# A change to a kernel

A Trainium2 kernel in Tile. Each change is traced through the code before it is run; then its result is given, and at the end why.

## The inputs

The reference program's inputs, by name, type and shape:

~~~text
x: float32 [128, 64, 256]
adj: float32 [64, 64]
L0_gnn_W1: float32 [512, 256]
L0_gnn_b1: float32 [512]
L0_gnn_g1: float32 [512]
L0_gnn_be1: float32 [512]
L0_gnn_W2: float32 [256, 512]
L0_gnn_b2: float32 [256]
L0_gnn_g2: float32 [256]
L0_gnn_be2: float32 [256]
L1_gnn_Wc: float32 [256, 256]
L1_gnn_bc: float32 [256]
L1_gnn_g1: float32 [256]
L1_gnn_be1: float32 [256]
L1_gnn_Wq: float32 [256, 256]
L1_gnn_Wk: float32 [256, 256]
L1_gnn_Wv: float32 [256, 256]
L1_gnn_Wo: float32 [256, 256]
L1_gnn_bo: float32 [256]
L1_gnn_g2: float32 [256]
L1_gnn_be2: float32 [256]
L1_gnn_W1: float32 [256, 512]
L1_gnn_b1: float32 [512]
L1_gnn_W2: float32 [512, 256]
L1_gnn_b2: float32 [256]
L1_gnn_g3: float32 [256]
L1_gnn_be3: float32 [256]
L2_gnn_Wg0: float32 [256, 256]
L2_gnn_bg0: float32 [256]
L2_gnn_Wg1: float32 [256, 256]
L2_gnn_bg1: float32 [256]
L2_gnn_Wih: float32 [4, 1024, 256]
L2_gnn_Whh: float32 [4, 1024, 256]
L2_gnn_bih: float32 [4, 1024]
L2_gnn_bhh: float32 [4, 1024]
L3_gnn_W: float32 [256, 256]
L3_gnn_a: float32 [512, 1]
~~~

## The kernel

This version passes the check below. Parts that the changes do not touch are left out, as marked.

~~~python
import heapq
from contextlib import ExitStack
import concourse.bass as bass
import concourse.tile as tile
from concourse import mybir
from concourse._compat import with_exitstack
from concourse.masks import make_identity
F32 = mybir.dt.float32
AF = mybir.ActivationFunctionType
ALU = mybir.AluOpType
AX = mybir.AxisListType
PSUM = bass.MemoryType.PSUM
P = 128
B, N, D = 128, 64, 256
NBLK = 16
TB = 512
NT = 4
HID = 512
MS = 4
BIG = 3.0e38
EIG_STEPS = 26
TEMPS = 8
NG = 4
BG = B // NG
EPS = 1e-5
LAG, LAG_T = 0.06, 0.2
MARGIN = {"T": 2.0, "V": 0.5, "S": 0.5}
@with_exitstack
def kernel_body(ctx: ExitStack, tc: tile.TileContext, a: dict, out: bass.AP):
    nc = tc.nc
    V, S, G, T = nc.vector, nc.scalar, nc.gpsimd, nc.tensor
    def bc_mid(ap, n):
        return ap.unsqueeze(1).to_broadcast([ap.shape[0], n, ap.shape[1]])
    def bc_last(ap, n):
        return ap.unsqueeze(2).to_broadcast([ap.shape[0], ap.shape[1], n])
    def tm(s):
        return s.rearrange("p (t d) -> p t d", t=NT)
    def fm(s):
        return s.rearrange("p (c k) -> p c k", c=2)
# ... lines 40 to 44 left out
    class Stock:
        def __init__(self, items):
            self.items, self.free, self.shut = [], [], {}
            self.add(items, 0.0)
        def add(self, items, t, part=None):
            for it in items:
                heapq.heappush(self.free, (t, len(self.items)))
                self.items.append((it, part))
        def take(self):
            return heapq.heappop(self.free)[1]
        def __getitem__(self, j):
            return self.items[j][0]
        def give(self, j, t=None):
            if Clock.task is not None and self is mem:
                Clock.task[5] -= 1
            heapq.heappush(self.free, (Clock.end if t is None else t, j))
        def close(self, part):
            self.shut[part] = sum(1 for _, p in self.items if p == part)
        def withdraw(self, spared):
            for f in sorted(self.free, reverse=True):
                part = self.items[f[1]][1]
                if part in self.shut and spared():
                    self.free.remove(f)
                    heapq.heapify(self.free)
                    self.shut[part] -= 1
    class Stream:
        def __init__(self, width, prio, tasks, urgent=False):
            self.width, self.prio, self.tasks, self.n = width, prio, tasks, 0
            self.urgent = urgent
    done = {}
    def mark(*key):
        done[key] = Clock.end
    def ready(*keys):
        if all(k in done for k in keys):
            return max([0.0] + [done[k] for k in keys])
        return None
    def step(e, us, ps=0, sl=0, waits=True, at=None, tbl=None):
        return (e, us, ps, sl, waits, at, tbl)
    def flow(streams, margin):
# ... lines 84 to 105 left out
            def safe(r, sl):
                left = len(mem.free) - sl
                for short, held, rank in lack:
                    if r is not None and rank == r[0]:
                        short, held = short - sl, held + sl
                    if short > left:
                        return False
                    left += held
                return True
# ... lines 115 to 148 left out
    cp = ctx.enter_context(tc.tile_pool(name="const", bufs=1))
    big = ctx.enter_context(tc.tile_pool(name="big", bufs=1))
    dram = ctx.enter_context(tc.tile_pool(name="dram", bufs=1, space=bass.MemoryType.DRAM))
    psp = ctx.enter_context(tc.tile_pool(name="ps", bufs=1, space=PSUM))
    sm = ctx.enter_context(tc.tile_pool(name="small", bufs=6))
    def ctile(shape, name, pool=cp):
        return pool.tile(shape, F32, tag=name, name=name)
    Xp = [ctile([P, 2, NT * D], f"x{i}", big) for i in range(NBLK // 2)]
    Xs = [Xp[i // 2][:, i % 2, :] for i in range(NBLK)]
    X = [tm(s) for s in Xs]
    Hg = [ctile([P, 4 * NT * D], f"h{g}", big) for g in range(NG)]
    Hs = [Hg[i // 4][:, (i % 4) * NT * D : (i % 4 + 1) * NT * D] for i in range(NBLK)]
    H = [fm(s) for s in Hs]
    hT = [t.rearrange("p (c n b) -> p c n b", c=2, n=N) for t in Hg]
    XD = [dram.tile([P, NT, D], F32, tag=f"xd{i}", name=f"xd{i}") for i in range(NBLK)]
    PS = Stock([ctile([P, NT * D], f"ps{j}", psp) for j in range(4)])
    mem = Stock([ctile([P, NT * D], f"t{j}", big) for j in range(TEMPS)])
    WA = ctile([P, 4, 2 * D], "wA", big)
    WB = ctile([P, 4, 2 * D], "wB", big)
# ... lines 168 to 170 left out
    wp = c0.enter_context(tc.tile_pool(name="w_l0", bufs=1))
    bdA = ctile([P, P], "bdA", wp)
    bdAT = ctile([P, P], "bdAT")
    adj2 = ctile([P, N], "adj2", wp)
    halves = slice(0, N), slice(N, P)
# ... lines 176 to 185 left out
    ident = ctile([P, P], "ident")
# ... lines 187 to 191 left out
    AhT = ctile([P, P], "AhT", wp)
    LnT = ctile([P, P], "LnT")
    def stats(y):
        n = y.shape[1]
        st = sm.tile([P, n, 6], F32, tag="ln_st", name="ln_st")
        mv = sm.tile([P, n, 2], F32, tag="ln_mv", name="ln_mv")
        rs = sm.tile([P, n], F32, tag="ln_rs", name="ln_rs")
        for t in range(n):
            V.bn_stats(st[:, t, :], y[:, t, :])
            V.bn_aggr(mv[:, t, :], st[:, t, :])
        V.tensor_scalar(rs, mv[:, :, 1], EPS, None, ALU.add)
        return mv, rs
    def ln_steps(y):
        yield step("V", 2.45)
        mv, rs = stats(y)
        yield step("G", 1.0)
        G.tensor_tensor(rs, rs, neghalf[:, :NT], ALU.pow)
        yield step("V", 1.9)
        for t in range(NT):
            V.tensor_scalar(
                y[:, t, :], y[:, t, :], mv[:, t, 0:1], rs[:, t : t + 1], ALU.subtract, ALU.mult
            )
    def ln_affine_steps(y, g, b):
        yield step("V", 2.45)
        mv, rs = stats(y)
        yield step("G", 1.0)
        G.tensor_tensor(rs, rs, neghalf[:, :NT], ALU.pow)
        yield step("V", 3.4)
        for t in range(NT):
            V.scalar_tensor_tensor(y[:, t, :], y[:, t, :], mv[:, t, 0:1], g, ALU.subtract, ALU.mult)
            o = b if len(b.shape) == 2 else b[:, t, :]
            dst = y if len(b.shape) == 2 else b
            V.scalar_tensor_tensor(dst[:, t, :], y[:, t, :], rs[:, t : t + 1], o, ALU.mult, ALU.add)
    def ln_steps_act(y):
        n = y.shape[1]
        yield step("V", 0.6 * n)
        mv, rs = stats(y)
        yield step("G", 1.0)
        G.tensor_tensor(rs, rs, neghalf[:, :n], ALU.pow)
        yield step("V", 0.2)
        nm = sm.tile([P, n], F32, tag="ln_nm", name="ln_nm")
        V.scalar_tensor_tensor(nm, mv[:, :, 0], -1.0, rs, ALU.mult, ALU.mult)
        yield step("S", 0.6 * n)
        for t in range(n):
            S.activation(
                y[:, t, :], y[:, t, :], AF.Identity, scale=rs[:, t : t + 1], bias=nm[:, t : t + 1]
            )
    def aggregate(ps, y, mT):
        for c in range(2):
            for t in range(NT):
                T.matmul(
                    ps[:, c, t * P : (t + 1) * P],
                    y[:, t, c * P : (c + 1) * P],
                    mT,
                    start=True,
                    stop=True,
                )
    def to_fm(ps, y):
        for c in range(2):
            for t in range(y.shape[1]):
                T.transpose(ps[:, c, t * P : (t + 1) * P], y[:, t, c * P : (c + 1) * P], ident)
    def to_tm(ps, yT):
        for t in range(ps.shape[1]):
            for c in range(2):
                T.transpose(ps[:, t, c * P : (c + 1) * P], yT[:, c, t * P : (t + 1) * P], ident)
    def mm_fm(ps, w, yT, nk, off=0):
        for c in range(2):
            for k in range(nk):
                T.matmul(
                    ps[:, c, :],
                    w[:, k, (off + c) * P : (off + c + 1) * P],
                    yT[:, k, :],
                    start=(k == 0),
                    stop=(k == nk - 1),
                )
    def mm_tm(ps, yT, w, nk):
        for t in range(NT):
            for k in range(nk):
                T.matmul(
                    ps[:, t, :],
                    yT[:, k, t * P : (t + 1) * P],
                    w[:, k, :],
                    start=(k == 0),
                    stop=(k == nk - 1),
                )
    def by_chunk(ap):
        return ap.rearrange("(k p) m -> p k m", p=P)
    def load_w(pool, name, ap, queue=nc.sync):
        k, m = ap.shape
        w = ctile([P, k // P, m], name, pool)
        queue.dma_start(w, by_chunk(ap))
        return w
    def load_rows(r, aps):
        for j, ap in enumerate(aps):
            nc.sync.dma_start(r[:, j, :], ap.partition_broadcast(P))
    def load_col(pool, name, ap):
        r = ctile(list(ap.shape), name, pool)
        nc.sync.dma_start(r, ap)
        return r
    bn = {}
    with c0:
        ep = c0.enter_context(tc.tile_pool(name="eig", bufs=2))
# ... lines 294 to 316 left out
        def pse(n):
            e_turn[0] ^= 1
            return e_ps[:, e_turn[0], :n]
        def etile(name, n=P, bufs=2):
            return ep.tile([P, n], F32, tag=name, name=name, bufs=bufs)
        Sy = etile("Sy", bufs=1)
        d3 = etile("d3", 2, 1)
        V.scalar_tensor_tensor(Sy, bdA, 1.0, bdAT, ALU.mult, ALU.add, accum_out=d3[:, 0:1])
        tmp = etile("etmp")
        V.scalar_tensor_tensor(tmp, bdA, 1.0, ident, ALU.mult, ALU.mult, accum_out=d3[:, 1:2])
# ... lines 327 to 334 left out
        T.matmul(pa, An, dg, start=True, stop=True)
        V.tensor_scalar(AhT, pa, dinv, None, ALU.mult)
        def eig():
# ... lines 338 to 353 left out
            M = etile("eM")
            V.scalar_tensor_tensor(M, ident, sh, Sy, ALU.mult, ALU.add)
            for _ in range(EIG_STEPS):
# ... lines 357 to 370 left out
                M = etile("eM")
# ... lines 372 to 387 left out
            t_ = etile("etmp")
            V.tensor_scalar(t_, bdAT, 2.0, r_, ALU.mult, ALU.mult)
            V.tensor_tensor(LnT, t_, ident, ALU.subtract)
        def bn_coeffs(name, nch, st, g, be):
            mv = ctile([P, nch, 2], f"{name}mv")
# ... lines 393 to 408 left out
        def first_block(i):
            if i >= len(early):
                yield step("Q", 6.0, sl=1)
                xs = mem.take()
                nc.sync.dma_start(tm(mem[xs]), x_blk[i])
            else:
                xs = early[i]
            yield step("T", 1.8, ps=1, sl=1)
            ps = PS.take()
            ag = mem.take()
            aggregate(fm(PS[ps]), tm(mem[xs]), AhT)
            mem.give(xs)
            yield step("V", 1.25, ps=-1)
            aggT = fm(mem[ag])
            V.tensor_copy(aggT, fm(PS[ps]))
            PS.give(ps)
            for hf in range(2):
                dst = fm(Xs[i]) if hf == 0 else H[i]
                yield step("T", 3.45, ps=1)
                ps = PS.take()
                mm_fm(fm(PS[ps]), W1T, aggT, 2, off=2 * hf)
                if hf:
                    mem.give(ag)
                yield step("S", 1.3, ps=-1, waits=hf == 1)
                for c in range(2):
                    f = 2 * hf + c
                    S.activation(dst[:, c, :], fm(PS[ps])[:, c, :], AF.Identity, bias=cols["b1"][:, f : f + 1])
                PS.give(ps)
                yield step("V", 1.25, waits=hf == 1)
# ... lines 438 to 440 left out
        def second_block(i):
            sc1, sh1 = bn["bn1"]
            src = [(fm(Xs[i]) if f < 2 else H[i])[:, f % 2, :] for f in range(4)]
            yield step("S", 2.8)
            for f in range(4):
                S.activation(src[f], src[f], AF.Relu, scale=sc1[:, f : f + 1], bias=sh1[:, f : f + 1])
            yield step("T", 6.9, ps=1)
            ps = PS.take()
# ... lines 449 to 484 left out
        flow([Stream(6, 0, tasks)], {"T": 2.0})
        PS.give(0)
        Wc, Wq, Wk, Wv = (WA[:, j, :].rearrange("p (k m) -> p k m", k=2) for j in range(4))
        W1 = WB[:, 0:2, :]
        W2 = WB[:, 2:4, :].rearrange("p j (k m) -> p (j k) m", k=2)
        for k, w in zip(("Wc", "Wq", "Wk", "Wv", "Wo", "W1", "W2"), (Wc, Wq, Wk, Wv, Wo, W1, W2)):
            nc.sync.dma_start(w, by_chunk(a[f"L1_gnn_{k}"]))
        names = ("bc", "g1", "be1", "bo", "g2", "b2", "g3", "be3")
        load_rows(rows, [a[f"L1_gnn_{k}"] for k in names])
        row = {k: bc_mid(rows[:, j, :], NT) for j, k in enumerate(names)}
        b1c = load_col(cp, "l1b1", a["L1_gnn_b1"])
        g2c = ctile([P, 2], "g2c")
        be2c = ctile([P, 2], "be2c")
        nc.sync.dma_start(g2c, a["L1_gnn_g2"].rearrange("(c p) -> p c", p=P))
        nc.sync.dma_start(be2c, a["L1_gnn_be2"].rearrange("(c p) -> p c", p=P))
        rb2 = rows[:, names.index("b2"), :]
        be2 = ctile([P, D], "be2", wp)
        nc.sync.dma_start(be2, a["L1_gnn_be2"].partition_broadcast(P))
        V.tensor_tensor(rb2, rb2, be2, ALU.add)
    sc2, sh2 = bn["bn2"]
    Wv_par = Wv.rearrange("p k (u r e) -> p k r u e", u=2, r=2)
    def end_block(i):
        x = X[i]
        yield step("Q", 6.0, sl=1)
        xin = mem.take()
        nc.sync.dma_start(tm(mem[xin]), x_blk[i])
        yield step("S", 1.4)
        for c in range(2):
            S.activation(
                H[i][:, c, :], H[i][:, c, :], AF.Identity, scale=sc2[:, c : c + 1], bias=sh2[:, c : c + 1]
            )
        yield step("T", 0.9, ps=1)
        ps = PS.take()
        to_tm(tm(PS[ps]), H[i])
        mark("h", i)
        yield step("V", 1.25, ps=-1)
        V.tensor_tensor(x, tm(PS[ps]), tm(mem[xin]), ALU.add)
        PS.give(ps)
        mem.give(xin)
        yield from ln_steps_act(x)
        mark("end", i)
    def block(i):
        x = X[i]
        mark("begun", i)
        yield step("T", 1.8, ps=1, sl=1)
        ps = PS.take()
        s_xp = mem.take()
        aggregate(fm(PS[ps]), x, LnT)
        yield step("S", 1.05, ps=-1)
        S.copy(mem[s_xp], PS[ps])
        PS.give(ps)
        yield step("T", 3.45, ps=1, sl=1)
        ps = PS.take()
        s_y = mem.take()
        mm_tm(tm(PS[ps]), fm(mem[s_xp]), Wc, 2)
        mem.give(s_xp)
        yield step("V", 1.25, ps=-1)
        y = tm(mem[s_y])
        V.tensor_tensor(y, tm(PS[ps]), row["bc"], ALU.add)
        PS.give(ps)
        yield from ln_affine_steps(y, rows[:, names.index("g1"), :], rows[:, names.index("be1"), :])
        yield step("V", 1.25)
        V.scalar_tensor_tensor(y, y, 0.0, x, ALU.max, ALU.add)
        yield step("T", 0.9, ps=1, sl=1)
        ps = PS.take()
        s_x1 = mem.take()
        to_fm(fm(PS[ps]), y)
        yield step("S", 1.05, ps=-1)
        x1T = fm(mem[s_x1])
        S.copy(mem[s_x1], PS[ps])
        PS.give(ps)
        qk = []
        for w in (Wq, Wk):
            yield step("T", 3.45, ps=1, sl=1)
            ps = PS.take()
            qk.append(mem.take())
            mm_fm(fm(PS[ps]), w, x1T, 2)
            yield step("S", 1.05, ps=-1, waits=False)
            if w is Wq:
                S.activation(mem[qk[-1]], PS[ps], AF.Copy, scale=0.125)
            else:
                S.copy(mem[qk[-1]], PS[ps])
            PS.give(ps)
        qT, kT = fm(mem[qk[0]]), fm(mem[qk[1]])
        yield step("T", 3.6, ps=1, sl=1)
        ps = PS.take()
        s_v = mem.take()
        pv = PS[ps].rearrange("p (b u e) -> p b u e", b=8, u=2)
        for b in range(8):
            for r in range(2):
                for k in range(2):
# ... lines 576 to 581 left out
                    )
        mem.give(s_x1)
        yield step("S", 1.05, ps=-1, waits=False)
        v = mem[s_v].rearrange("p (b u e) -> p b u e", b=8, u=2)
        S.copy(mem[s_v], PS[ps])
        PS.give(ps)
        yield step("G", 2.4, waits=False)
        G.tensor_tensor(y, y, row["bo"], ALU.add)
        yield step("T", 1.8, ps=1, sl=1)
        ps = PS.take()
        s_e = mem.take()
        pq = PS[ps].rearrange("p (r g m) -> p r g m", r=2, g=8)
        for b in range(8):
            t, s = b // 2, b % 2
            for u in range(2):
                for r in range(2):
                    T.matmul(
                        pq[s * N : (s + 1) * N, r, 2 * t + u, :],
                        qT[r * N : (r + 1) * N, u, b * N : (b + 1) * N],
                        kT[r * N : (r + 1) * N, u, b * N : (b + 1) * N],
                        start=True,
                        stop=True,
                    )
        for j in qk:
            mem.give(j)
        yield step("V", 1.4, ps=-1)
        e = mem[s_e].rearrange("p (g r m) -> p g r m", g=8, r=2)
        em = mem[s_e].rearrange("p (h m) -> p h m", h=16)
        for r in range(2):
            V.tensor_tensor(e[:, :, r, :], pq[:, r, :, :], bc_mid(cap1, 8), ALU.min)
        PS.give(ps)
        yield step("V", 2.5)
        mx = sm.tile([P, 16], F32, tag="mx", name="mx")
        V.reduce_max(mx, em, axis=AX.X)
# ... lines 616 to 618 left out
        yield step("V", 1.5)
        sums = sm.tile([P, 16], F32, tag="sums", name="sums")
        V.reduce_sum(sums, em, axis=AX.X)
        V.reciprocal(sums, sums)
        yield step("G", 1.9)
        G.tensor_tensor(em, em, bc_last(sums, N), ALU.mult)
        yield step("T", 0.9, ps=1, sl=1)
        ps = PS.take()
        s_a = mem.take()
        pt = PS[ps].rearrange("p (g m) -> p g m", g=8)
        for g in range(8):
            T.transpose(pt[:, g, :], e[:, g, :, :].rearrange("p r m -> p (r m)"), ident)
        mem.give(s_e)
        yield step("S", 1.05, ps=-1)
        aT = mem[s_a].rearrange("p (g m) -> p g m", g=8)
        S.copy(mem[s_a], PS[ps])
        PS.give(ps)
        yield step("T", 2.0, ps=1, sl=1)
        ps = PS.take()
        s_o = mem.take()
        po = fm(PS[ps])
        for b in range(8):
            t, s = b // 2, b % 2
            for u in range(2):
                for r in range(2):
                    T.matmul(
                        po[r * N : (r + 1) * N, u, b * N : (b + 1) * N],
                        v[r * N : (r + 1) * N, b, u, :],
                        aT[r * N : (r + 1) * N, 2 * t + u, s * N : (s + 1) * N],
                        start=True,
                        stop=True,
                    )
        mem.give(s_v)
        mem.give(s_a)
        yield step("S", 1.05, ps=-1)
        S.copy(mem[s_o], PS[ps])
        PS.give(ps)
        yield step("T", 3.45, ps=1)
        ps = PS.take()
        mm_tm(tm(PS[ps]), fm(mem[s_o]), Wo, 2)
        mem.give(s_o)
        yield step("V", 1.25, ps=-1)
        V.tensor_tensor(y, tm(PS[ps]), y, ALU.add)
        PS.give(ps)
        yield from ln_steps(y)
        yield step("T", 0.9, ps=1, sl=1)
        ps = PS.take()
        s_x2 = mem.take()
        to_fm(fm(PS[ps]), y)
        yield step("S", 1.4, ps=-1)
        x2T = fm(mem[s_x2])
        for c in range(2):
            S.activation(
                x2T[:, c, :], fm(PS[ps])[:, c, :], AF.Identity, scale=g2c[:, c : c + 1], bias=be2c[:, c : c + 1]
            )
        PS.give(ps)
        yield step("G", 4.7, waits=False)
        G.tensor_tensor(y, y, row["g2"], ALU.mult)
        G.tensor_tensor(y, y, row["b2"], ALU.add)
        gs = []
        for hf in range(2):
            yield step("T", 3.45, ps=1, sl=1)
            ps = PS.take()
            gs.append(mem.take())
            mm_fm(fm(PS[ps]), W1, x2T, 2, off=2 * hf)
            if hf:
                mem.give(s_x2)
            yield step("S", 1.4, ps=-1, waits=hf == 1, tbl="gelu")
            for c in range(2):
                f = 2 * hf + c
                S.activation(
                    fm(mem[gs[hf]])[:, c, :], fm(PS[ps])[:, c, :], AF.Gelu, bias=b1c[:, f : f + 1]
                )
            PS.give(ps)
# ... lines 693 to 695 left out
        ps = PS.take()
        for t in range(NT):
            for k in range(4):
                T.matmul(
                    tm(PS[ps])[:, t, :],
                    fm(mem[gs[k // 2]])[:, k % 2, t * P : (t + 1) * P],
                    W2[:, k, :],
# ... lines 703 to 714 left out
    gw = ctx.enter_context(tc.tile_pool(name="w_gcn", bufs=1))
    WL = {1: (ctile([P, 2, 4 * D], "wL", gw),)}
# ... lines 717 to 739 left out
        ps = PS.take()
# ... lines 741 to 750 left out
    def score_columns():
        yield step("Q", 4.0, sl=1)
        s = mem.take()
        WT = mem[s][:, : 2 * D].rearrange("p (k m) -> p k m", k=2)
        nc.sync.dma_start(WT, by_chunk(a["L3_gnn_WT"]))
        yield step("T", 1.5, ps=1)
        ps = PS.take()
# ... lines 758 to 773 left out
    def hT_block(i):
        return hT[i // 4][:, :, :, (i % 4) * 8 : (i % 4) * 8 + 8]
    def lstm(p, n, parts, x_of, out_of):
        us = n * 1.68e-3
        v_us, g_us, s_us = (0.05 + n * r for r in (1.25e-3, 2.3e-3, 1.15e-3))
        def bias(g, c):
            return bl[:, p - 1, 2 * g + c : 2 * g + c + 1]
        def of(sl):
            return mem[sl][:, : 2 * n].rearrange("p (c k) -> p c k", c=2)
        def spread(ap, q):
            m, shape = parts[q]
            ap = ap[..., m]
            if len(ap.shape) == 2:
                return ap.rearrange("p (w b) -> p w b", w=shape)
            return ap.rearrange("p c (w b) -> p c w b", w=shape)
        def products(pair, ps=1, sl=1):
# ... lines 790 to 804 left out
        def gates(pair, t, ps, sl):
            t = yield step("S", 0.1 + n * 2.5e-3, ps=-1, at=t, waits=False, tbl="sigmoid")
            for j, (g, c) in enumerate(pair):
                S.activation(of(sl)[:, j], fm(PS[ps])[:, j, :n], AF.Tanh if g == 2 else AF.Sigmoid, bias=bias(g, c))
            PS.give(ps)
            return t, sl
        def last_h(c, o, th):
            for q in range(len(parts)):
                out_of(q, c, spread(o, q), spread(th, q))
# ... lines 814 to 850 left out
        def product(g, name, y, dst, first=False):
            for k in range(2):
                T.matmul(
                    dst, WS[p][name](k, g), y[:, k], start=first and k == 0, stop=k == 1, skip_group_check=not first
                )
        def shaped(ap):
            d = " ".join("pc"[: len(ap.shape) - 1])
            return ap.rearrange(f"{d} (w b) -> {d} w b", w=parts[0][1])
# ... lines 859 to 874 left out
            def places(g):
                v = PS[tiles[g]].rearrange("p (j k) -> p j k", j=4)[:, :, :hn]
                return v, mem[act[g]][:, : 2 * n].rearrange("p (j k) -> p j k", j=4)
            def stage1(g):
                t = yield step("T", 2 * us, ps=1, sl=1, at=lambda: sums_at(p, t_1), waits=False)
                tiles[g], act[g] = PS.take(), mem.take()
                v, y = places(g)
                product(g, "A11", x_u, shaped(v[:, 0, :]), first=True)
                product(g, "S1", T1, v[:, 3, :], first=True)
                at[g, "a"] = yield step("S", copy_us, at=t - us, waits=False)
                S.copy(y[:, 0, :], v[:, 0, :])
                at[g, "e"] = yield step("S", copy_us, at=t, waits=False)
                S.copy(y[:, 3, :], v[:, 3, :])
            def differences():
                yield step("V", two_us, at=h_at, waits=False)
                V.tensor_tensor(T2, h_v, T1, ALU.subtract)
                t_h.append((yield step("V", two_us, at=h_at, waits=False)))
                V.tensor_tensor(shaped(T3), shaped(h_v), x_v, ALU.subtract)
                t_h.append((yield step("G", g_us, at=t_h[1], waits=False)))
                G.tensor_tensor(T4, h_u, T2, ALU.subtract)
            def stage2(g):
                v, y = places(g)
                yield step("T", us, at=h_at, waits=False)
                product(g, "A12", h_u, v[:, 2, :])
                yield step("T", us, at=max(h_at, at[g, "e"]), waits=False)
                product(g, "S4", h_v, v[:, 3, :])
                t = yield step("T", us, at=max(t_h[1], at[g, "a"]), waits=False)
                product(g, "S2", T2, v[:, 0, :])
                at[g] = yield step("V", half_us, at=t, waits=False)
                V.tensor_copy(y[:, 1, :], v[:, 0, :])
            def stage3(g):
                v, y = places(g)
                t = yield step("T", us, at=at[g], waits=False)
                product(g, "S3", T3, v[:, 0, :])
                at[g, "0"] = yield step("V", two_us, at=at[g], waits=False)
                V.tensor_tensor(y[:, 0:2, :], v[:, 2:4, :], y[:, 0:2, :], ALU.add)
                at[g] = yield step("V", half_us, at=t, waits=False)
                V.tensor_tensor(y[:, 3, :], v[:, 0, :], y[:, 3, :], ALU.add)
            def stage4(g):
                v, y = places(g)
                f = AF.Tanh if g == 2 else AF.Sigmoid
                t = yield step("T", us, at=max(t_h[2], at[g]), waits=False)
                product(g, "A22", T4, v[:, 0, :])
                yield step("S", 0.1 + n * 1.15e-3, at=at[g, "0"], waits=False, tbl="sigmoid")
                S.activation(of(act[g])[:, 0], of(act[g])[:, 0], f, bias=bias(g, 0))
                yield step("S", copy_us, at=at[g], waits=False, tbl="sigmoid")
                S.activation(y[:, 3, :], y[:, 3, :], f, bias=bias(g, 1))
                at[g] = yield step("S", copy_us, ps=-1, at=t, waits=False, tbl="sigmoid")
                S.activation(y[:, 2, :], v[:, 0, :], f, bias=bias(g, 1))
                PS.give(tiles[g])
# ... lines 925 to 963 left out
    def plain_steps(p, n, us, of, bias, x_of, shaped, last_h, s_cell, s_h, h_at):
        v_us, g_us, s_us = (0.05 + n * r for r in (1.25e-3, 2.3e-3, 1.15e-3))
        for s in range(1, p):
# ... lines 967 to 984 left out
            for c in range(2):
# ... lines 986 to 988 left out
                A, F = of(sa), of(sb)
# ... lines 990 to 1009 left out
            if not last:
                s_h = h_new
            h_at = t
        yield step("V", 0.0, at=h_at, waits=False)
        mem.give(s_cell)
    def gcn_block(i):
        yield step("T", 1.8, ps=1, sl=1)
        ps = PS.take()
        s_a = mem.take()
        aggregate(fm(PS[ps]), X[i], bdAT)
        yield step("Q", 4.0, waits=False)
        nc.sync.dma_start(XD[i], X[i])
        mem.add([Xs[i]], Clock.end, part=("x", i // 2) if i < 8 else None)
        mark("x", i)
        yield step("S", 1.05, ps=-1)
        S.copy(mem[s_a], PS[ps])
        PS.give(ps)
        yield step("T", 3.45, ps=1, sl=1)
        ps = PS.take()
        s_h1 = mem.take()
        mm_tm(tm(PS[ps]), fm(mem[s_a]), Wg0, 2)
        mem.give(s_a)
        yield step("V", 1.25, ps=-1)
        h1 = tm(mem[s_h1])
        V.tensor_tensor(h1, tm(PS[ps]), bc_mid(rb0, NT), ALU.add)
        PS.give(ps)
        yield step("S", 1.05)
        S.activation(mem[s_h1], mem[s_h1], AF.Relu)
        yield step("T", 1.8, ps=1, sl=1)
        ps = PS.take()
        s_a = mem.take()
        aggregate(fm(PS[ps]), h1, bdAT)
        mem.give(s_h1)
        yield step("S", 1.05, ps=-1)
        S.copy(mem[s_a], PS[ps])
        PS.give(ps)
        yield step("T", 3.45, ps=1, sl=1)
        ps = PS.take()
        s_h2 = mem.take()
        mm_fm(fm(PS[ps]), Wg1, fm(mem[s_a]), 2)
        mem.give(s_a)
        yield step("V", 1.4, ps=-1)
        h2 = fm(mem[s_h2])
        for c in range(2):
            V.tensor_tensor(
                h2[:, c, :].rearrange("p (b n) -> p b n", b=8),
                fm(PS[ps])[:, c, :].rearrange("p (b n) -> p b n", b=8),
                bc_mid(rb1[:, c, :], 8),
                ALU.add,
            )
        PS.give(ps)
        t = yield step("S", 1.05)
        S.activation(mem[s_h2], mem[s_h2], AF.Relu)
        def out_of(q, c, o, th):
            V.tensor_tensor(
                hT_block(i)[:, c, :, :].rearrange("p n b -> p b n"), o, th, ALU.mult
            )
        yield step("T", 0.0)
        h2 = h2.rearrange("p c (b n) -> p c b n", b=8)
        yield from lstm(1, TB, [(slice(0, TB), 8)], lambda s, q: h2, out_of)
        yield step("V", 0.0)
        mem.give(s_h2)
        mark("p", 1, i)
    def unit(p, g, w0, nw, b0, nb):
        src = hT[g][:, :, w0 * p : (w0 + nw) * p, b0 : b0 + nb].rearrange("p c (w q) b -> p c w q b", q=p)
        hn = nw * nb // 2
        even = nw % 2 == 0
        parts = [(slice(q * hn, (q + 1) * hn), nw // 2 if even else nw) for q in range(2)]
        if nb < BG:
            parts = [(slice(0, 2 * hn), nw)]
        def half(ap, q):
            if len(parts) == 1:
                return ap
            if even:
                return ap[..., q * nw // 2 : (q + 1) * nw // 2, :]
            return ap[..., q * nb // 2 : (q + 1) * nb // 2]
        def x_of(s, q):
            return half(src[:, :, :, s, :], q)
        def out_of(q, c, o, th):
            V.tensor_tensor(half(src[:, c, :, p - 1, :], q), o, th, ALU.mult)
        yield from lstm(p, nw * nb, parts, x_of, out_of)
        mark("p", p, g, w0, nw, b0, nb)
    def units_of(p, g):
        if p == 4:
            u = [(0, 16, 0, BG)] if g < NG - 1 else [(0, 16, b, BG // 2) for b in (0, BG // 2)]
        else:
            u = [(w, n, 0, BG) for w, n in {2: ((0, 16), (16, 16)), 3: ((0, 12), (12, 9))}[p]]
        return [("p", p, g) + k for k in u]
    WS = {}
    def load_lstm(p, ih, hh):
        WL[p] = ih, hh
        for w, k in ((ih, "Wih"), (hh, "Whh")):
            yield step("Q", 8.0)
            nc.sync.dma_start(w, by_chunk(a[f"L2_gnn_{k}"][p - 1]))
        mark("w", p)
# ... lines 1105 to 1110 left out
        def block(w, c):
            return lambda k, g: w[:, k, g, c, :]
        def whole(w):
            return lambda k, g: w[k][g]
        def gates(ms):
            return ms[0].rearrange("p (g m) -> p g m", m=P) if len(ms) == 1 else None
# ... lines 1117 to 1136 left out
    def sums_at(p, t):
        return None if ("ws", p) not in done else max(t, done[("ws", p)])
    def last_block(i, t0=0, nt=NT):
        yield step("Q", 4.0, sl=1)
        s_x = mem.take()
        x = tm(mem[s_x])[:, :nt, :]
        nc.sync.dma_start(x, XD[i][:, t0 : t0 + nt, :])
        r = nt / NT
        yield step("S", 2.2 * r, sl=1)
        s_h = mem.take()
        hb = fm(mem[s_h])[:, :, : nt * P]
        for c in range(2):
            S.copy(
                hb[:, c, :].rearrange("p (b n) -> p b n", n=N),
                hT_block(i)[:, c, :, 2 * t0 : 2 * (t0 + nt)].rearrange("p n b -> p b n"),
            )
        yield step("T", 0.9 * r, ps=1)
        ps = PS.take()
        px = tm(PS[ps])[:, :nt, :]
        to_tm(px, hb)
        mem.give(s_h)
        mark("read", i)
        yield step("V", 0.1 + 1.2 * r, ps=-1)
        V.tensor_tensor(x, px, x, ALU.add)
        PS.give(ps)
        yield from ln_steps_act(x)
        yield step("T", 0.9 * r, ps=1, sl=1)
        ps = PS.take()
        s_xT = mem.take()
        px = fm(PS[ps])[:, :, : nt * P]
        to_fm(px, x)
        yield step("S", 0.3 + 1.1 * r, ps=-1)
        xT = fm(mem[s_xT])[:, :, : nt * P]
        pairs, into = (ap.rearrange("p c (u e k) -> p c u e k", e=2, k=P) for ap in (px, xT))
        S.copy(into[:, :, :, 0], pairs[:, :, :, 0])
        for h in range(2):
            S.copy(into[:, :, :, 1, halves[1 - h]], pairs[:, :, :, 1, halves[h]])
        PS.give(ps)
        s12 = sm.tile([P, NT, 2], F32, tag="s12", name="s12")
        for t in range(0, nt, 2):
            end = t == nt - 2
            yield step("T", 1.75, ps=1, sl=int(t == 0))
            ps = PS.take()
            pw = fm(PS[ps])
            if t == 0:
                s_w = mem.take()
                Wh = tm(mem[s_w])
            for j in range(2):
                for k in range(2):
                    T.matmul(
                        pw[:, j, : D + 2],
                        xT[:, k, (t + j) * P : (t + j + 1) * P],
                        Wx[:, k, :],
                        start=(k == 0),
                        stop=(k == 1),
                    )
            if end:
                mem.give(s_xT)
            yield step("V", 0.2, waits=end)
            V.tensor_copy(s12[:, t : t + 2, :], pw[:, :, D : D + 2])
            yield step("S", 0.7, ps=-1, waits=False)
            S.copy(Wh[:, t : t + 2, :], pw[:, :, :D])
            PS.give(ps)
        yield step("G", 0.1 + 0.5 * r, sl=1)
        s_e = mem.take()
        e, aT, d = (mem[s_e][:, j * nt * N : (j + 1) * nt * N].rearrange("p (t m) -> p t m", t=nt) for j in range(3))
        G.tensor_tensor(d, bc_mid(unit2, nt), bc_last(s12[:, :nt, 1], N), ALU.mult)
        yield step("T", 0.1 + 0.9 * r, ps=1)
        ps = PS.take()
        pe = PS[ps][:, : nt * N].rearrange("p (t m) -> p t m", t=nt)
        T.matmul(pe, bdones, d, start=True, stop=False)
        T.matmul(pe, ident, bc_last(s12[:, :nt, 0], N), start=False, stop=True)
        yield step("V", 0.3 + 1.2 * r, ps=-1)
        mx = sm.tile([P, NT], F32, tag="mx3", name="mx3")
# ... lines 1211 to 1216 left out
        sums = sm.tile([P, NT], F32, tag="sums3", name="sums3")
# ... lines 1218 to 1223 left out
        ps = PS.take()
        pt = PS[ps][:, : nt * N].rearrange("p (t m) -> p t m", t=nt)
# ... lines 1226 to 1232 left out
        ps = PS.take()
        po = PS[ps].rearrange("p (e u d) -> p e u d", e=2, u=2)
# ... lines 1235 to 1263 left out
    def lend(g):
        mem.add([Hs[i] for i in range(4 * g, 4 * g + 4)], Clock.end, part=("h", g))
    def call(f, *args):
        f(*args)
    def all_of(p):
        return ready(*[k for g in range(NG) for k in units_of(p, g)])
    def closed(g):
        return g < 2 or mem.shut.get(("h", g)) == 0
# ... lines 1272 to 1311 left out
    def pieces(*ws, n=2 * D):
        ws = [w.rearrange("p j m -> p (j m)") for w in ws]
        return [[w[:, j : j + n]] for w in ws for j in range(0, w.shape[1], n)]
    def tiles(j):
        return Xp[j]
    def wide(w):
        return w.rearrange("p (k j) m -> p k (j m)", k=2)
# ... lines 1319 to 1326 left out
    def units_at_end(i):
        b = i % 4 * 8
        return [u for u in units_of(4, i // 4) if u[-2] <= b < u[-2] + u[-1]]
    def last_of(i, *part):
        return (lambda: ready(("wx",), *units_at_end(i)), lambda: last_block(i, *part), 3)
    early = NBLK - NBLK // NG
# ... lines 1333 to 1348 left out
_OUT = ((B, N, D), "float32")
# ... lines 1350 to 1366 left out
def kernel(**inputs):
# ... lines 1368 to 1374 left out
    for name, v in _layout(inputs).items():
        arrays[f"in_{name}_dram"] = v
        args[name] = nc.dram_tensor(
            f"in_{name}_dram", v.shape, _mybir.dt.from_np(v.dtype), kind="ExternalInput"
        ).ap()
    shape, dtype = _OUT
    out = nc.dram_tensor("out_0_dram", shape, _mybir.dt.from_np(_np.dtype(dtype)), kind="ExternalOutput").ap()
# ... lines 1382 to 1386 left out
~~~

## The check

Each version is built for the chip and then run in the instruction-level simulator with its race detector on. The run must end, and the outputs must be finite and agree with the reference within bounds. A version can fail by a data race, a semaphore race, a deadlock, NaN or inf, wrong values, a read of memory that it has not written, or a refusal by the build. The simulator fills memory that was never written with NaN and refuses most reads of bytes that still belong to an earlier tile. Tile gives a tile its slot at its first write; tiles of one tag take their slots in the order in which the code first writes them, while other ready work may be reordered; a deadlock over slots is found when the kernel is built. The race detector takes semaphore waits and drains, with what follows from them, as order. Queue order serves between TensorE's matmuls and transposes, except in the row-tile case below; on another engine it does not order a compute instruction's write after an earlier compute instruction's read, whatever the distance. It also counts as data races, when nothing orders them, two engines on one PSUM bank and 32-partition quadrant, reads included; two matmuls from different row tiles of one tiling mode into one bank and quadrant; and two Pool instructions in which different Q7 cores both read or both write the same 16 partitions, the cores being counted from each operand's start partition. A wait on an engine's compute instruction covers its earlier compute instructions. Most reads of SBUF or PSUM bytes last written under another tensor's name are refused, padding included.

## Change 1, to the kernel above

~~~diff
--- before.py
+++ after.py
@@ -236,24 +236,36 @@
             S.activation(
                 y[:, t, :], y[:, t, :], AF.Identity, scale=rs[:, t : t + 1], bias=nm[:, t : t + 1]
             )
+    def part(ps, s, g):
+        return ps[:, s * TB + g * N : s * TB + (g + 1) * N]
+    def joined(ps, n=2 * NT):
+        return ps.rearrange("p (s g e) -> p g s e", s=2, e=N)[:, :n]
+    def runs(ap):
+        if len(ap.shape) == 2:
+            return ap.rearrange("p (g s e) -> p g s e", s=2, e=N)
+        return ap.rearrange("p t (c s e) -> p (t c) s e", s=2, e=N)
     def aggregate(ps, y, mT):
         for c in range(2):
             for t in range(NT):
-                T.matmul(
-                    ps[:, c, t * P : (t + 1) * P],
-                    y[:, t, c * P : (c + 1) * P],
-                    mT,
-                    start=True,
-                    stop=True,
-                )
+                for s, h in enumerate(halves):
+                    T.matmul(
+                        part(ps, s, c * NT + t),
+                        y[h, t, c * P : (c + 1) * P],
+                        mT[h, h],
+                        start=True,
+                        stop=True,
+                    )
     def to_fm(ps, y):
+        n = y.shape[1]
         for c in range(2):
-            for t in range(y.shape[1]):
-                T.transpose(ps[:, c, t * P : (t + 1) * P], y[:, t, c * P : (c + 1) * P], ident)
+            for t in range(n):
+                for s, h in enumerate(halves):
+                    T.transpose(part(ps, s, c * n + t), y[h, t, c * P : (c + 1) * P], ident[h, h])
     def to_tm(ps, yT):
-        for t in range(ps.shape[1]):
+        for t in range(yT.shape[2] // P):
             for c in range(2):
-                T.transpose(ps[:, t, c * P : (c + 1) * P], yT[:, c, t * P : (t + 1) * P], ident)
+                for s, h in enumerate(halves):
+                    T.transpose(part(ps, s, 2 * t + c), yT[h, c, t * P : (t + 1) * P], ident[h, h])
     def mm_fm(ps, w, yT, nk, off=0):
         for c in range(2):
             for k in range(nk):
@@ -413,14 +425,14 @@
                 nc.sync.dma_start(tm(mem[xs]), x_blk[i])
             else:
                 xs = early[i]
-            yield step("T", 1.8, ps=1, sl=1)
+            yield step("T", 0.95, ps=1, sl=1)
             ps = PS.take()
             ag = mem.take()
-            aggregate(fm(PS[ps]), tm(mem[xs]), AhT)
+            aggregate(PS[ps], tm(mem[xs]), AhT)
             mem.give(xs)
             yield step("V", 1.25, ps=-1)
             aggT = fm(mem[ag])
-            V.tensor_copy(aggT, fm(PS[ps]))
+            V.tensor_copy(runs(mem[ag]), joined(PS[ps]))
             PS.give(ps)
             for hf in range(2):
                 dst = fm(Xs[i]) if hf == 0 else H[i]
@@ -488,7 +500,12 @@
         W1 = WB[:, 0:2, :]
         W2 = WB[:, 2:4, :].rearrange("p j (k m) -> p (j k) m", k=2)
         for k, w in zip(("Wc", "Wq", "Wk", "Wv", "Wo", "W1", "W2"), (Wc, Wq, Wk, Wv, Wo, W1, W2)):
-            nc.sync.dma_start(w, by_chunk(a[f"L1_gnn_{k}"]))
+            src = by_chunk(a[f"L1_gnn_{k}"])
+            if k in ("Wq", "Wk", "Wv"):
+                for m, j in ((slice(0, P), slice(0, P)), (slice(P, P + N), slice(P + N, 2 * P)), (slice(P + N, 2 * P), slice(P, P + N))):
+                    nc.sync.dma_start(w[:, :, m], src[:, :, j])
+            else:
+                nc.sync.dma_start(w, src)
         names = ("bc", "g1", "be1", "bo", "g2", "b2", "g3", "be3")
         load_rows(rows, [a[f"L1_gnn_{k}"] for k in names])
         row = {k: bc_mid(rows[:, j, :], NT) for j, k in enumerate(names)}
@@ -513,12 +530,12 @@
             S.activation(
                 H[i][:, c, :], H[i][:, c, :], AF.Identity, scale=sc2[:, c : c + 1], bias=sh2[:, c : c + 1]
             )
-        yield step("T", 0.9, ps=1)
-        ps = PS.take()
-        to_tm(tm(PS[ps]), H[i])
+        yield step("T", 0.5, ps=1)
+        ps = PS.take()
+        to_tm(PS[ps], H[i])
         mark("h", i)
         yield step("V", 1.25, ps=-1)
-        V.tensor_tensor(x, tm(PS[ps]), tm(mem[xin]), ALU.add)
+        V.tensor_tensor(runs(x), joined(PS[ps]), runs(mem[xin]), ALU.add)
         PS.give(ps)
         mem.give(xin)
         yield from ln_steps_act(x)
@@ -526,12 +543,12 @@
     def block(i):
         x = X[i]
         mark("begun", i)
-        yield step("T", 1.8, ps=1, sl=1)
+        yield step("T", 0.95, ps=1, sl=1)
         ps = PS.take()
         s_xp = mem.take()
-        aggregate(fm(PS[ps]), x, LnT)
+        aggregate(PS[ps], x, LnT)
         yield step("S", 1.05, ps=-1)
-        S.copy(mem[s_xp], PS[ps])
+        S.copy(runs(mem[s_xp]), joined(PS[ps]))
         PS.give(ps)
         yield step("T", 3.45, ps=1, sl=1)
         ps = PS.take()
@@ -545,13 +562,13 @@
         yield from ln_affine_steps(y, rows[:, names.index("g1"), :], rows[:, names.index("be1"), :])
         yield step("V", 1.25)
         V.scalar_tensor_tensor(y, y, 0.0, x, ALU.max, ALU.add)
-        yield step("T", 0.9, ps=1, sl=1)
+        yield step("T", 0.5, ps=1, sl=1)
         ps = PS.take()
         s_x1 = mem.take()
-        to_fm(fm(PS[ps]), y)
+        to_fm(PS[ps], y)
         yield step("S", 1.05, ps=-1)
         x1T = fm(mem[s_x1])
-        S.copy(mem[s_x1], PS[ps])
+        S.copy(runs(mem[s_x1]), joined(PS[ps]))
         PS.give(ps)
         qk = []
         for w in (Wq, Wk):
@@ -591,17 +608,18 @@
         ps = PS.take()
         s_e = mem.take()
         pq = PS[ps].rearrange("p (r g m) -> p r g m", r=2, g=8)
-        for b in range(8):
-            t, s = b // 2, b % 2
+        for t in range(NT):
             for u in range(2):
-                for r in range(2):
-                    T.matmul(
-                        pq[s * N : (s + 1) * N, r, 2 * t + u, :],
-                        qT[r * N : (r + 1) * N, u, b * N : (b + 1) * N],
-                        kT[r * N : (r + 1) * N, u, b * N : (b + 1) * N],
-                        start=True,
-                        stop=True,
-                    )
+                for s in range(2):
+                    b = 2 * t + s
+                    for r in range(2):
+                        T.matmul(
+                            pq[s * N : (s + 1) * N, r, 2 * t + u, :],
+                            qT[r * N : (r + 1) * N, u, b * N : (b + 1) * N],
+                            kT[r * N : (r + 1) * N, u, b * N : (b + 1) * N],
+                            start=True,
+                            stop=True,
+                        )
         for j in qk:
             mem.give(j)
         yield step("V", 1.4, ps=-1)
@@ -622,18 +640,18 @@
         V.reciprocal(sums, sums)
         yield step("G", 1.9)
         G.tensor_tensor(em, em, bc_last(sums, N), ALU.mult)
-        yield step("T", 0.9, ps=1, sl=1)
+        yield step("T", 0.5, ps=1, sl=1)
         ps = PS.take()
         s_a = mem.take()
-        pt = PS[ps].rearrange("p (g m) -> p g m", g=8)
         for g in range(8):
-            T.transpose(pt[:, g, :], e[:, g, :, :].rearrange("p r m -> p (r m)"), ident)
+            for s, h in enumerate(halves):
+                T.transpose(part(PS[ps], s, g), mem[s_e][h, g * P : (g + 1) * P], ident[h, h])
         mem.give(s_e)
         yield step("S", 1.05, ps=-1)
         aT = mem[s_a].rearrange("p (g m) -> p g m", g=8)
-        S.copy(mem[s_a], PS[ps])
-        PS.give(ps)
-        yield step("T", 2.0, ps=1, sl=1)
+        S.copy(runs(mem[s_a]), joined(PS[ps]))
+        PS.give(ps)
+        yield step("T", 1.3, ps=1, sl=1)
         ps = PS.take()
         s_o = mem.take()
         po = fm(PS[ps])
@@ -642,9 +660,9 @@
             for u in range(2):
                 for r in range(2):
                     T.matmul(
-                        po[r * N : (r + 1) * N, u, b * N : (b + 1) * N],
-                        v[r * N : (r + 1) * N, b, u, :],
-                        aT[r * N : (r + 1) * N, 2 * t + u, s * N : (s + 1) * N],
+                        po[halves[r ^ u], u, b * N : (b + 1) * N],
+                        v[halves[r], b, u, :],
+                        aT[halves[r], 2 * t + u, s * N : (s + 1) * N],
                         start=True,
                         stop=True,
                     )
@@ -661,15 +679,19 @@
         V.tensor_tensor(y, tm(PS[ps]), y, ALU.add)
         PS.give(ps)
         yield from ln_steps(y)
-        yield step("T", 0.9, ps=1, sl=1)
+        yield step("T", 0.5, ps=1, sl=1)
         ps = PS.take()
         s_x2 = mem.take()
-        to_fm(fm(PS[ps]), y)
+        to_fm(PS[ps], y)
         yield step("S", 1.4, ps=-1)
         x2T = fm(mem[s_x2])
         for c in range(2):
             S.activation(
-                x2T[:, c, :], fm(PS[ps])[:, c, :], AF.Identity, scale=g2c[:, c : c + 1], bias=be2c[:, c : c + 1]
+                runs(mem[s_x2])[:, c * NT : (c + 1) * NT],
+                joined(PS[ps])[:, c * NT : (c + 1) * NT],
+                AF.Identity,
+                scale=g2c[:, c : c + 1],
+                bias=be2c[:, c : c + 1],
             )
         PS.give(ps)
         yield step("G", 4.7, waits=False)
@@ -1013,16 +1035,16 @@
         yield step("V", 0.0, at=h_at, waits=False)
         mem.give(s_cell)
     def gcn_block(i):
-        yield step("T", 1.8, ps=1, sl=1)
+        yield step("T", 0.95, ps=1, sl=1)
         ps = PS.take()
         s_a = mem.take()
-        aggregate(fm(PS[ps]), X[i], bdAT)
+        aggregate(PS[ps], X[i], bdAT)
         yield step("Q", 4.0, waits=False)
         nc.sync.dma_start(XD[i], X[i])
         mem.add([Xs[i]], Clock.end, part=("x", i // 2) if i < 8 else None)
         mark("x", i)
         yield step("S", 1.05, ps=-1)
-        S.copy(mem[s_a], PS[ps])
+        S.copy(runs(mem[s_a]), joined(PS[ps]))
         PS.give(ps)
         yield step("T", 3.45, ps=1, sl=1)
         ps = PS.take()
@@ -1035,13 +1057,13 @@
         PS.give(ps)
         yield step("S", 1.05)
         S.activation(mem[s_h1], mem[s_h1], AF.Relu)
-        yield step("T", 1.8, ps=1, sl=1)
+        yield step("T", 0.95, ps=1, sl=1)
         ps = PS.take()
         s_a = mem.take()
-        aggregate(fm(PS[ps]), h1, bdAT)
+        aggregate(PS[ps], h1, bdAT)
         mem.give(s_h1)
         yield step("S", 1.05, ps=-1)
-        S.copy(mem[s_a], PS[ps])
+        S.copy(runs(mem[s_a]), joined(PS[ps]))
         PS.give(ps)
         yield step("T", 3.45, ps=1, sl=1)
         ps = PS.take()
@@ -1150,27 +1172,26 @@
                 hb[:, c, :].rearrange("p (b n) -> p b n", n=N),
                 hT_block(i)[:, c, :, 2 * t0 : 2 * (t0 + nt)].rearrange("p n b -> p b n"),
             )
-        yield step("T", 0.9 * r, ps=1)
-        ps = PS.take()
-        px = tm(PS[ps])[:, :nt, :]
-        to_tm(px, hb)
+        yield step("T", 0.5 * r, ps=1)
+        ps = PS.take()
+        to_tm(PS[ps], hb)
         mem.give(s_h)
         mark("read", i)
         yield step("V", 0.1 + 1.2 * r, ps=-1)
-        V.tensor_tensor(x, px, x, ALU.add)
+        V.tensor_tensor(runs(x), joined(PS[ps], 2 * nt), runs(x), ALU.add)
         PS.give(ps)
         yield from ln_steps_act(x)
-        yield step("T", 0.9 * r, ps=1, sl=1)
+        yield step("T", 0.5 * r, ps=1, sl=1)
         ps = PS.take()
         s_xT = mem.take()
-        px = fm(PS[ps])[:, :, : nt * P]
-        to_fm(px, x)
-        yield step("S", 0.3 + 1.1 * r, ps=-1)
-        xT = fm(mem[s_xT])[:, :, : nt * P]
-        pairs, into = (ap.rearrange("p c (u e k) -> p c u e k", e=2, k=P) for ap in (px, xT))
-        S.copy(into[:, :, :, 0], pairs[:, :, :, 0])
-        for h in range(2):
-            S.copy(into[:, :, :, 1, halves[1 - h]], pairs[:, :, :, 1, halves[h]])
+        to_fm(PS[ps], x)
+        yield step("S", 0.2 + 0.95 * r, ps=-1)
+        xT = mem[s_xT][:, : 2 * nt * P]
+        into = xT.rearrange("p (g f e) -> p g f e", f=4, e=N)
+        pairs = joined(PS[ps], 2 * nt).rearrange("p (g f) s e -> p g f s e", f=2)
+        for s, f in enumerate((slice(0, 4, 3), slice(1, 3))):
+            S.copy(into[:, :, f], pairs[:, :, :, s])
+        xT = xT.rearrange("p (c k) -> p c k", c=2)
         PS.give(ps)
         s12 = sm.tile([P, NT, 2], F32, tag="s12", name="s12")
         for t in range(0, nt, 2):
~~~

### Trace

1. Hunks in order.
- New helpers: `part(ps, s, g)` is columns s·512 + g·64 to +64 of a [128, 1024] PSUM tile. `joined` views that tile as p g s e, and `runs` views SBUF as p g s e.
- `aggregate`, `to_fm`, `to_tm`: each 128-row product becomes two 64-row products, half s writing bank s.
- `first_block`, `end_block`, `block`, `gcn_block`: callers pass the flat tile, copies use `runs`/`joined`, and step times shrink.
- Wq, Wk, Wv: three DMAs each, and columns 128:192 and 192:256 trade places.
- Score loop reordered to t, u, s, r.
- The attention transpose is split by halves.
- `po[halves[r ^ u], ...]` replaces `po[r half, ...]`.
- `last_block`: new `xT` layout with two copies.
- No pool, tag or tile shape changes.

2. Banks of the split products. A PS tile is 1024 fp32 per partition, or 4096 bytes, which is two banks. s=0, g=0 is columns 0:64 and s=0, g=7 is 448:512, both in bank 0. s=1, g=0 is 512:576 and s=1, g=7 is 960:1024, both in bank 1. The operands for s=0 start at partition 0 and those for s=1 at partition 64, so row tile 0 writes only bank 0 and row tile 64 only bank 1. The Trainium skill, "PSUM — Partial Sum Buffer", says different row tiles may not reach one bank at once, and this split keeps them apart. Each product has `start=True, stop=True`, or is a transpose, so a bit clear leaves finished columns intact.

3. Values of `aggregate`. Old column t·128 + j of chunk c summed y[k]·mT[k, j] over 128 rows. New column (s, e) sums y[k]·mT[k, s·64+e] over half s only. The two agree if the matrix is block-diagonal.
- `LnT = t_ - ident` with `t_` a per-row scaling of `bdAT`, so it inherits the shape of `bdAT`.
- The writers of `bdA`, `bdAT`, `An` and `dg` are left out.
- A 128-partition tile holds two graphs of N=64 nodes, which requires no mixing across halves.
- Both operands are sliced by the same `h`, so their start partitions match.

4. Layouts. `runs` flat index g·128 + s·64 + e with g = c·4 + t equals c·512 + t·128 + s·64 + e, the `fm` index.
- `to_fm`, g=5, s=1: input `y[64:128, 1, 128:256]`, output [128, 64] at columns 832:896, copied to flat 704:768, which is c=1, t=1, tokens 64:128. Correct.
- `to_tm`: input `yT[h, c, t·128:...]` gives token partitions and features c·128 + s·64 + e. `runs(x)` with `(t c)` = 2t + c addresses t·256 + c·128 + s·64 + e, the same element.
- The x2T activation slices g in 0:4 for c=0 and 4:8 for c=1, matching `g2c[:, c]`.
- Each VectorE op keeps one PSUM input, and its SBUF inputs start at partition 0.

5. Tile reuse. Every `ps{j}` tile is written in one step, evacuated by S or V, then `PS.give`. The next user's matmuls into a bank wait on that read, which waited on the earlier matmuls. Row tile 64 writing bank 0 in a later step is therefore ordered by semaphore after row tile 0's writes. The step times feed only `flow`, which is partly left out.

6. Weight swap. The three DMAs write disjoint columns 0:128, 128:192 and 192:256, which together cover all 256, under the same tile name. Runs are 256 or 512 bytes. Heads are 64 wide (scale 0.125). After the swap, chunk u=1 of qT and kT holds head 3 on partitions 0:64 and head 2 on 64:128. Slot (u, r) is head 2u + (r^u) for both q and k. `Wv_par` splits columns as (u r e), so v slot (u, r) is the same head; the v matmul itself is left out. No q, k or v bias appears in `names`.

7. Scores. For t=0, u=0, s=0: r=0 writes bank 0 partitions 0:64 and r=1 writes bank 1. The bank index is r and the row tile is r on every trip, up to t=3, u=1, b=7. The order changes and the addresses do not.

8. Attention transpose. The input `mem[s_e][h, g·128:(g+1)·128]` is e[h, g, (r m)]. The output has partitions (r m) and columns query n of graph s, and is copied to aT[:, g, s·64 + n], as `aT[halves[r], 2t+u, s·N:...]` reads it.

9. Output matmuls. `po = fm(PS[ps])`, so the bank is u and the row tile is r. Do two row tiles meet in one bank and quadrant?

| u | r | bank | output partitions |
|---|---|---|---|
| 0 | 0 | 0 | 0:64 |
| 0 | 1 | 0 | 64:128 |
| 1 | 0 | 1 | 64:128 |
| 1 | 1 | 1 | 0:64 |

Each bank half has one row tile for all b, so the quadrants are disjoint. Slot (1, 0) is head 3 and lands on partitions 64:128 of chunk 1, features 192:256. Slot (1, 1) is head 2 and lands on features 128:192. `Wo` is loaded unswapped and sees the original order. The tile positions (0, 64) and (64, 0) are of the kind the score loop issues with r ≠ s, and the Trainium skill, "TensorE: Matmul & The Clock Gate", lists 0 and 64 as legal for row and column.

10. `last_block`, first half. With nt below 4, `to_tm` writes g < 2·nt in each bank, since `hb.shape[2] // P` = nt. `joined(PS[ps], 2 * nt)` reads exactly those columns. `runs(x)` on `x[:, :nt]` merges t (step 256) with c (step 128, count 2), which is a uniform step.

11. `last_block`, xT. `to_fm` uses index c·nt + t. For nt=4, `pairs` splits it into g' = 0..3 and f = t mod 2, so g' = 2c + u. The merged slice has step 64 and splits cleanly. The old layout per 256-column pair was [even s0, even s1, odd s1, odd s0].
- s=0: `slice(0, 4, 3)` picks slots 0 and 3, taking even s0 and odd s0.
- s=1: `slice(1, 3)` picks slots 1 and 2, taking even s1 and odd s1.

That reproduces the old order, and all four slots are written. Both sides have shape [128, nt, 2, 64]. For nt=2, `xT` is flat 0:512, g' = c, and the final view has chunk step 256. The matmuls read `xT[:, k, 0:128]` and `128:256`, all written. Both copies are on ScalarE, each reading one bank. An even nt follows from `range(0, nt, 2)` with `end = t == nt - 2`.

12. Access patterns. `joined` has free steps 64, 512, 1 with counts 8, 2, 64. That is three free dimensions, all inside one partition row of the tile, and every column read was written in the same step. The full-tile copies span two banks, with no second engine reading either before `PS.give`.

13. Weighing. No printed line gives a fault. The riskiest new access is the stream of alternating row tiles into one PS tile, closed by `s * TB` in `part`. Next is the crossed `halves[r ^ u]` output, which the column swap balances. The remaining doubt sits in the 64-row transposes at partition 64, the stepped slice `slice(0, 4, 3)` at build, and a new schedule out of `flow`. The version is expected to build, run without a race and match the reference.

Verdict before the run: it passes the check (chance of passing: 77 in 100).

### Result

The version passed the check. It also gave the right result on a Trainium2 chip.

## Why change 1 passed

A near version failed with a data race:

~~~text
PsumBankConflict: PSUM bank conflict (core 0): PE WRITE(ps2_99) and the earlier PE WRITE(ps2_99) both use PSUM bank 5, partitions 0-31, and nothing orders them: the earlier instruction is PE instruction #6760 and engine PE is only synchronized with PE instructions through #6756. PSUM collision: two Tensor Engine matmuls from different row tiles (stationary operands at SBUF partitions 64 and 0, tiling mode 64x128) write the same PSUM bank quadrant (partitions 0-127 and 0-127) without ordering. The PE array runs different row tiles of one tiling mode concurrently; on trn2 this is NRT error 1004 (PSUM_COLLISION) at 4 or more fp32 columns per matmul and silently wrong sums at 1-2 columns.
[cut]
~~~

From that version to this one:

~~~diff
--- before.py
+++ after.py
@@ -256,12 +256,10 @@
                         stop=True,
                     )
-    def to_fm(ps, y, turn=False):
+    def to_fm(ps, y):
         n = y.shape[1]
         for c in range(2):
             for t in range(n):
                 for s, h in enumerate(halves):
-                    T.transpose(
-                        part(ps, s ^ (t % 2) if turn else s, c * n + t), y[h, t, c * P : (c + 1) * P], ident[h, h]
-                    )
+                    T.transpose(part(ps, s, c * n + t), y[h, t, c * P : (c + 1) * P], ident[h, h])
     def to_tm(ps, yT):
         for t in range(yT.shape[2] // P):
@@ -1187,8 +1185,11 @@
         ps = PS.take()
         s_xT = mem.take()
-        to_fm(PS[ps], x, turn=True)
-        yield step("S", 0.1 + 0.95 * r, ps=-1)
+        to_fm(PS[ps], x)
+        yield step("S", 0.2 + 0.95 * r, ps=-1)
         xT = mem[s_xT][:, : 2 * nt * P]
-        S.copy(runs(xT), joined(PS[ps], 2 * nt))
+        into = xT.rearrange("p (g f e) -> p g f e", f=4, e=N)
+        pairs = joined(PS[ps], 2 * nt).rearrange("p (g f) s e -> p g f s e", f=2)
+        for s, f in enumerate((slice(0, 4, 3), slice(1, 3))):
+            S.copy(into[:, :, f], pairs[:, :, :, s])
         xT = xT.rearrange("p (c k) -> p c k", c=2)
         PS.give(ps)
~~~

It holds because every split product keeps one row tile to one bank. `part(ps, s, g)` starts at column `s * TB + g * N` with g from 0 to 7; a bank holds 512 fp32 and `TB = 512`, so operands at partition 0 write the tile's first bank and operands at partition 64 its second. The rule comes from the Trainium skill, "PSUM — Partial Sum Buffer": different row tiles may not reach one bank at once, and measured, such writes into one bank and quadrant raise error 1004. The message agrees.

The easiest place to break it is `last_block`, where odd token tiles need their halves swapped. The near version swapped them in PSUM with `part(ps, s ^ (t % 2) if turn else s, c * n + t)`. With `turn=True`, the second bank takes t=0, s=1 (partition 64) and then at once t=1, s=0 (partition 0), both over partitions 0-127. That fits the message's "stationary operands at SBUF partitions 64 and 0"; it names no source line, so this pair is likely.

Here `T.transpose(part(ps, s, c * n + t), ...)` fixes the bank by s, and the swap is done on ScalarE by the two copies over `slice(0, 4, 3)` and `slice(1, 3)`. The right result on the chip, not the simulator pass, supports it for hardware.

The trace in hindsight. One sentence of step 5 is false as written: not every `ps{j}` tile is written in one step, since in `lstm` the functions `stage1` to `stage4` write `PS[tiles[g]]` over several steps with reads between them. Change 1 does not touch those lines, and there too `PS.give(tiles[g])` follows the last read, so the verdict does not turn on it. Step 2 decided it: `s * TB` ties each row tile to one bank, which the near version lost; step 11 checked the copies that do the swap instead, and step 9 the shared banks with disjoint quadrants. Step 3 inferred the block-diagonal form with the writers of `bdA` and `bdAT` left out; steps 5, 6 and 11 rested on left-out lines of `flow`, the v matmul and the `nt` callers. The pass settles step 13's doubts: the 64-row transposes at partition 64 and `slice(0, 4, 3)` build, and the new schedule showed no race.

To carry over. When 128-row matmuls or transposes are split into 64-row halves, tabulate for each instruction its operand start partition, PSUM bank and output quadrants, and check that no bank and quadrant takes both row tiles without a wait between them. An index that permutes the halves on the PSUM side, such as `s ^ (t % 2)`, needs that table redone.
